# Pool scratch memset between quads of feature gathers in the edge stage

A Trainium2 kernel in raw Bass, reviewed for correctness before it was run.

## The reference

~~~python
import numpy as np
import jax
import jax.numpy as jnp
def _softmax(x, axis=-1):
    return jax.nn.softmax(x, axis=axis)
def _gelu(x):
    return jax.nn.gelu(x, approximate=True)
def _silu(x):
    return jax.nn.silu(x)
def _sigmoid(x):
    return jax.nn.sigmoid(x)
def _layernorm(x, axis=-1, eps=1e-05):
    m = jnp.mean(x, axis=axis, keepdims=True)
    v = jnp.var(x, axis=axis, keepdims=True)
    return (x - m) / jnp.sqrt(v + eps)
def _scatter_add(tgt, idx, src, axis=0):
    return tgt.at[idx].add(src)
def _segment_sum(src, seg, n):
    return jax.ops.segment_sum(src, seg, n)
kernel_name = 'mk_gnn_ffn_d1_gnn_r8_e10ea5'
def setup_inputs(seed: int=0):
    np.random.seed(seed)
    _w = jnp.asarray
    def _rec_inputs():
        import jax
        import jax.numpy as jnp
        _gk = jax.random.key(seed)
        x = -0.0001126 + 1 * jax.random.normal(jax.random.fold_in(_gk, 1), (3750, 256), jnp.float32)
        src = jax.random.randint(jax.random.fold_in(_gk, 2), (120000,), 0, 3750, jnp.int32)
        dst = jnp.minimum((3750 * jax.random.uniform(jax.random.fold_in(_gk, 3), (120000,)) ** 2.0).astype(jnp.int32), 29999)
        _o = jnp.argsort(dst, stable=True)
        src = src[_o]
        dst = dst[_o]
        edge_type_8 = jax.random.randint(jax.random.fold_in(_gk, 12), (120000,), 0, 8, jnp.int32)
        return (x, src, dst, edge_type_8)
    x, src, dst, edge_type_8 = _rec_inputs()
    def _L0_gnn_setup():
        import jax, jax.numpy as jnp
        import numpy as np
        N_NODES = 3750
        N_EDGES = 60000
        IN_FEAT = 256
        OUT_FEAT = 256
        N_RELS = 8
        N_HEADS = 4
        HEAD_DIM = OUT_FEAT // N_HEADS
        LEAKY_SLOPE = 0.2
        key = jax.random.key(seed)
        ks = jax.random.split(key, 8)
        inputs = jax.random.normal(ks[0], (N_NODES, IN_FEAT), dtype=jnp.float32)
        conv_weights = jax.random.normal(ks[1], (N_RELS, N_HEADS, IN_FEAT, HEAD_DIM), dtype=jnp.float32) * (1.0 / np.sqrt(IN_FEAT))
        attn_l = jax.random.normal(ks[2], (N_RELS, N_HEADS, HEAD_DIM), dtype=jnp.float32) * 0.1
        attn_r = jax.random.normal(ks[3], (N_RELS, N_HEADS, HEAD_DIM), dtype=jnp.float32) * 0.1
        h_bias = jax.random.normal(ks[4], (OUT_FEAT,), dtype=jnp.float32) * 0.02
        edge_src = jax.random.randint(ks[5], (N_EDGES,), 0, N_NODES, dtype=jnp.int32)
        edge_dst = jax.random.randint(ks[6], (N_EDGES,), 0, N_NODES, dtype=jnp.int32)
        edge_type = jax.random.randint(ks[7], (N_EDGES,), 0, N_RELS, dtype=jnp.int32)
        return {'inputs': inputs, 'conv_weights': conv_weights, 'attn_l': attn_l, 'attn_r': attn_r, 'h_bias': h_bias, 'edge_src': edge_src, 'edge_dst': edge_dst, 'edge_type': edge_type}
    _L0_gnn_all = _L0_gnn_setup()
    _L0_gnn_in = {k: v for k, v in _L0_gnn_all.items() if k in ('conv_weights', 'attn_l', 'attn_r', 'h_bias')}
    del _L0_gnn_all
    def _L0_ffn_setup():
        import jax, jax.numpy as jnp
        import numpy as np
        TOP_K = 2
        LN_EPS = 1e-05
        key = jax.random.key(seed)
        ks = jax.random.split(key, 8)
        B, S, D, E, H = (16, 1024, 256, 8, 1024)
        x = jax.random.normal(ks[0], (B, S, D), dtype=jnp.float32)
        Wr = jax.random.normal(ks[1], (D, E), dtype=jnp.float32) * 0.1
        br = jnp.zeros((E,), dtype=jnp.float32)
        ln_g = jnp.ones((E, D), dtype=jnp.float32)
        ln_b = jnp.zeros((E, D), dtype=jnp.float32)
        W1 = jax.random.normal(ks[2], (E, D, H), dtype=jnp.float32) * (1.0 / np.sqrt(D))
        b1 = jnp.zeros((E, H), dtype=jnp.float32)
        W2 = jax.random.normal(ks[3], (E, H, D), dtype=jnp.float32) * (1.0 / np.sqrt(H))
        b2 = jnp.zeros((E, D), dtype=jnp.float32)
        return {'x': x, 'Wr': Wr, 'br': br, 'ln_g': ln_g, 'ln_b': ln_b, 'W1': W1, 'b1': b1, 'W2': W2, 'b2': b2}
    _L0_ffn_all = _L0_ffn_setup()
    _L0_ffn_in = {k: v for k, v in _L0_ffn_all.items() if k in ('Wr', 'br', 'ln_g', 'ln_b', 'W1', 'b1', 'W2', 'b2')}
    del _L0_ffn_all
    return {'x': x, 'src': src, 'dst': dst, 'edge_type_8': edge_type_8, 'L0_gnn_conv_weights': _L0_gnn_in['conv_weights'], 'L0_gnn_attn_l': _L0_gnn_in['attn_l'], 'L0_gnn_attn_r': _L0_gnn_in['attn_r'], 'L0_gnn_h_bias': _L0_gnn_in['h_bias'], 'L0_ffn_Wr': _L0_ffn_in['Wr'], 'L0_ffn_br': _L0_ffn_in['br'], 'L0_ffn_ln_g': _L0_ffn_in['ln_g'], 'L0_ffn_ln_b': _L0_ffn_in['ln_b'], 'L0_ffn_W1': _L0_ffn_in['W1'], 'L0_ffn_b1': _L0_ffn_in['b1'], 'L0_ffn_W2': _L0_ffn_in['W2'], 'L0_ffn_b2': _L0_ffn_in['b2']}
def reference(x, src, dst, edge_type_8, L0_gnn_conv_weights, L0_gnn_attn_l, L0_gnn_attn_r, L0_gnn_h_bias, L0_ffn_Wr, L0_ffn_br, L0_ffn_ln_g, L0_ffn_ln_b, L0_ffn_W1, L0_ffn_b1, L0_ffn_W2, L0_ffn_b2):
    import jax
    import jax.numpy as jnp
    def _L0_gnn_ref(inputs, conv_weights, attn_l, attn_r, h_bias, edge_src, edge_dst, edge_type):
        import jax, jax.numpy as jnp
        import numpy as np
        N_NODES = 3750
        N_EDGES = 60000
        IN_FEAT = 256
        OUT_FEAT = 256
        N_RELS = 8
        N_HEADS = 4
        HEAD_DIM = OUT_FEAT // N_HEADS
        LEAKY_SLOPE = 0.2
        feat_all = jnp.einsum('ni,rhid->rnhd', inputs, conv_weights)
        feat_src_e = feat_all[edge_type, edge_src]
        feat_dst_e = feat_all[edge_type, edge_dst]
        el = jnp.sum(feat_src_e * attn_l[edge_type], axis=-1)
        er = jnp.sum(feat_dst_e * attn_r[edge_type], axis=-1)
        e = jax.nn.leaky_relu(el + er, negative_slope=LEAKY_SLOPE)
        m = jax.ops.segment_max(e, edge_dst, num_segments=N_NODES)
        ex = jnp.exp(e - m[edge_dst])
        denom = jax.ops.segment_sum(ex, edge_dst, num_segments=N_NODES)
        alpha = ex / denom[edge_dst]
        h = jax.ops.segment_sum(alpha[..., None] * feat_src_e, edge_dst, num_segments=N_NODES)
        h = h.reshape(N_NODES, OUT_FEAT) + h_bias
        return h
    def _L0_ffn_ref(x, Wr, br, ln_g, ln_b, W1, b1, W2, b2):
        import jax, jax.numpy as jnp
        import numpy as np
        TOP_K = 2
        LN_EPS = 1e-05
        B, S, D = x.shape
        N = B * S
        xt = x.reshape(N, D)
        logits = xt @ Wr + br
        probs = jax.nn.softmax(logits, axis=-1)
        top_p, top_idx = jax.lax.top_k(probs, TOP_K)
        weights = top_p / top_p.sum(axis=-1, keepdims=True)
        mu = xt.mean(axis=-1, keepdims=True)
        var = ((xt - mu) ** 2).mean(axis=-1, keepdims=True)
        xn = (xt - mu) * jax.lax.rsqrt(var + LN_EPS)
        xe = xn[None, :, :] * ln_g[:, None, :] + ln_b[:, None, :]
        h = jax.nn.gelu(jnp.einsum('end,edh->enh', xe, W1) + b1[:, None, :], approximate=False)
        y = jnp.einsum('enh,ehd->end', h, W2) + b2[:, None, :]
        y_tok = jnp.transpose(y, (1, 0, 2))
        sel = jnp.take_along_axis(y_tok, top_idx[:, :, None], axis=1)
        out = (weights[:, :, None] * sel).sum(axis=1)
        return out.reshape(B, S, D)
    x = x + _L0_gnn_ref(_layernorm(x, axis=-1), L0_gnn_conv_weights, L0_gnn_attn_l, L0_gnn_attn_r, L0_gnn_h_bias, src, dst, edge_type_8)
    x = x + _L0_ffn_ref(_layernorm(x, axis=-1)[None], L0_ffn_Wr, L0_ffn_br, L0_ffn_ln_g, L0_ffn_ln_b, L0_ffn_W1, L0_ffn_b1, L0_ffn_W2, L0_ffn_b2)[0]
    return x
_drawn_inputs = setup_inputs
def setup_inputs(seed=0):
    import zlib
    import numpy as np
    out = dict(_drawn_inputs(seed))
    spreads = {'L0_ffn_br': (0.0, 0.1),
     'L0_ffn_ln_g': (1.0, 0.2),
     'L0_ffn_ln_b': (0.0, 0.1),
     'L0_ffn_b1': (0.0, 0.1),
     'L0_ffn_b2': (0.0, 0.1)}
    factors = {}
    for name, (base, spread) in spreads.items():
        noise = np.random.default_rng([zlib.crc32(name.encode()), seed]).standard_normal(out[name].shape)
        drawn = base * np.exp(spread * noise) if base else spread * noise
        out[name] = jnp.asarray(drawn.astype(out[name].dtype))
    for name, factor in factors.items():
        out[name] = (out[name] * factor).astype(out[name].dtype)
    return out
~~~

## The kernel before

This version passed the check below.

Parts that the change does not touch are left out, as marked.

~~~python
from contextlib import ExitStack
import numpy as np
import concourse.bass as bass
import concourse.mybir as mybir
F32 = mybir.dt.float32
I32 = mybir.dt.int32
U32 = mybir.dt.uint32
ALU = mybir.AluOpType
ACT = mybir.ActivationFunctionType
AX = mybir.AxisListType
P = 128
N_NODES = 3750
N_EDGES = 120000
D = 256
HEADS = 4
HD = D // HEADS
RELS = 8
EXPERTS = 8
HID = 1024
TILES = -(-N_NODES // P)
ROWS = TILES * P
KD = D // P
KH = HID // P
FW = D + HEADS
UNIT = 128
BLK = 2
EBLOCKS = -(-N_EDGES // (BLK * UNIT))
CHUNK_ROWS = (EBLOCKS + 1) * BLK
PAIRS = EBLOCKS + TILES - 1
GB = 16
GU = GB * BLK
assert GU * HEADS == P
SIZES = [8] + [GB] * ((PAIRS - 18) // GB) + [10]
SHORT = GB - SIZES[0]
GROUPS = len(SIZES)
BASES = [sum(SIZES[:g]) for g in range(GROUPS)]
assert sum(SIZES) == PAIRS and all(n % 2 == 0 and 0 < n <= GB for n in SIZES)
QUAD = 4
BIG = 1.0e38
EPS = 1e-5
SLOPE = 0.2
GBUFS = 3
AHEAD = 3
LBP = 67
LBJ = EBLOCKS // LBP
assert LBP * LBJ == EBLOCKS
SLOT_TILE = 256
NODE_BUF = (GROUPS - 3) % GBUFS
assert NODE_BUF == 2
BATCHES_R = ((0, 6), (6, 16), (16, TILES))
EARLY1, EARLY2 = 5, 5
UNITS = (2 * N_NODES + EXPERTS * (P - 1)) // P
LEFT = UNITS - EARLY1 - 2 * EARLY2
N_BIG = -((EARLY1 + 2 * EARLY2 + EXPERTS - -(-2 * N_NODES // P)) // 2)
N_SMALL = LEFT - 2 * N_BIG
HALVES_OF = [1] * EARLY1 + [2] * EARLY2 + [1, 2] * 12 + [1, 2, 2] * 3
STEPS_E = len(HALVES_OF)
# ... lines 58 to 61 left out
REGION = ROWS + P
REGION_U = REGION // P
PAD_ROW = EXPERTS * REGION
NO_ROW = PAD_ROW + P
SLOTS = NO_ROW + 2 * P
IN_LAST = N_NODES - (TILES - 1) * P
W_BUFS = 3
DW = D + 2
# ... lines 70 to 73 left out
N_SLOT = max(N_BIG, N_SMALL, EARLY1, EARLY2)
C_ID, C_IOTA, C_MASKU, C_SELH, C_IOTA8, C_MASKB, C_THR, C_NUMBER, C_TILE, C_SELHT, C_TRI, C_HEAD, C_SLOT = (
    0, 128, 256, 288, 292, 300, 333, 362, 363, 392, 520, 648, 656)
C_NODE = C_SLOT + N_SLOT
C_AWAY = C_NODE + 1
C_W = C_AWAY + 2
# ... lines 80 to 105 left out
class Chain:
# ... lines 107 to 110 left out
    def __call__(self, ins):
        ins.then_inc(self.sem, 1)
        self.n += 1
        self.eng.wait_ge(self.sem, self.base + self.n)
def wait_apart(pool, sem, value, carrier):
    pool.wait_ge(sem, value)
    pool.sem_inc(carrier, 1)
def mean_var(dve, step, stats, mean, var):
    even, odd = stats[:, :, 1], stats[:, :, 4]
# ... lines 120 to 155 left out
def node_stage(nc, sb, x, conv, conv_t, attn, attn_rows, edges, numbers_dram, feats, slots_x, cst_dram, bias, xb_dram):
    with ExitStack() as ctx:
        def t(name, shape, dt=F32):
            return ctx.enter_context(nc.sbuf_tensor(name, shape, dt))
        def sem(name):
            return ctx.enter_context(nc.semaphore(name))
        W = D + 2 * HEADS
        BUFS = 3
        LEAD = 3
        BATCHES = ((0, LEAD + 1), (LEAD + 1, 14), (14, TILES))
        JOBS = [(i, pair) for pair in range(4) for i in range(LEAD)] + [(i, pair) for i in range(LEAD, TILES) for pair in range(4)]
        LAST_JOB = [max(n for n, job in enumerate(JOBS) if job[0] == i) for i in range(TILES)]
# ... lines 168 to 198 left out
        psF = ctx.enter_context(nc.psum_tensor("psF", [P, BUFS, 2, 512], F32))
        psT = ctx.enter_context(nc.psum_tensor("psT", [P, 512], F32))
        psW = ctx.enter_context(nc.psum_tensor("psW", [P, 512], F32))
# ... lines 202 to 226 left out
        COLUMNS = [PLAN0 + 7 + 4 * g for g in range(AHEAD)]
# ... lines 228 to 245 left out
        with nc.Block() as block:
# ... lines 247 to 302 left out
            @block.gpsimd
            def _(pool):
                pool.memset(acc[:], 0.0).then_inc(acc_zero, 1)
                pool.wait_ge(bias_in, 16)
                for b, (lo, hi) in enumerate(BATCHES):
                    pool.wait_ge(x_in[b], 16)
                    pool.wait_ge(std_ready, b + 1)
                    for i in range(lo, hi):
                        ins = pool.tensor_tensor(xb[:, i], xs[:, i], bias_all[:], ALU.add)
                    ins.then_inc(xb_ready, 1)
            @block.vector
# ... lines 314 to 409 left out
                    if i == LEAD + 1:
                        norms(2)
                        scales(2)
                    if i + 2 < TILES:
                        normalise(i + 2)
                    evacuate(dve, dve.tensor_copy, lambda n: not on_act(n), copied_dve, range(4 * i, 4 * i + 4))
                    if i == PLAN0 - 3:
                        count_blocks()
                    if i == PLAN0 - 1:
                        pass_pairs()
                    if i == PLAN0 + 1:
                        place_pairs()
                    if i in COLUMNS:
                        rows_of(COLUMNS.index(i))
                    if i - 1 in COLUMNS:
                        columns_of(COLUMNS.index(i - 1))
            @block.scalar
            def _(act):
                def deviation(b):
                    lo, hi = BATCHES[b]
                    act.wait_ge(var_ready, b + 1)
                    act.activation(std[:, lo:hi], std[:, lo:hi], ACT.Sqrt, bias=eps[:]).then_inc(std_ready, 1)
                def turned(i):
                    act.wait_ge(xT_ready, i + 1)
                    act.copy(xT[:, i % LEAD].rearrange("p k c -> p (k c)"), psT[:, 0:D]).then_inc(xT_copied, 1)
                deviation(0)
                turned(0)
                turned(1)
                for n in range(4 * LEAD):
                    evacuate(act, act.copy, on_act, copied_act, [n])
                    if n == 0:
                        turned(2)
                    if JOBS[n] == (0, 3):
                        turned(3)
                deviation(1)
                for i in range(LEAD, TILES):
                    if i > LEAD:
                        turned(i)
                    if i == LEAD + 1:
                        deviation(2)
                    evacuate(act, act.copy, on_act, copied_act, range(4 * i, 4 * i + 4))
            @block.tensor
            def _(pe):
                def turn(i):
                    pe.wait_ge(xh_ready, i + 1)
                    if i >= 1:
                        pe.wait_ge(xT_copied, i)
                    for k in range(KD):
                        ins = pe.transpose(psT[:, k * P:(k + 1) * P], xh[:, i % 2, k * P:(k + 1) * P], ident)
                    ins.then_inc(xT_ready, 1)
                def fold():
                    pe.wait_ge(wt_in, 16 * KD)
                    for k in range(KD):
                        for r in range(2):
                            at = k * 16 + r * 2 * HEADS
                            for c in range(KD):
                                ins = pe.matmul(psW[:, at:at + 2 * HEADS], wt[:, c, r, k * P:(k + 1) * P],
                                                attn_d[:, c, 2 * r:2 * r + 2].rearrange("p a h -> p (a h)"),
                                                start=c == 0, stop=c == KD - 1)
                    ins.then_inc(fold_ready, 1)
                def features(n):
                    i, pair = JOBS[n]
                    if n >= BUFS:
                        if on_act(n - BUFS):
                            pe.wait_ge(copied_act, act_done(n - BUFS))
                        else:
                            pe.wait_ge(copied_dve, dve_done(n - BUFS))
                    for j in range(2):
                        for k in range(KD):
                            ins = pe.matmul(psF[:, n % BUFS, j, 0:W], xT[:, i % LEAD, k], wext[:, k, 2 * pair + j],
                                            start=k == 0, stop=k == KD - 1)
                    ins.then_inc(pair_ready, 1)
                pe.wait_ge(attn_ready, 1)
                fold()
                turn(0)
                turn(1)
                for n in range(4 * LEAD):
                    i, pair = JOBS[n]
                    if i == 0:
                        pe.wait_ge(w_in[pair], 16 * KD)
                        pe.wait_ge(w_ready, pair + 1)
                    if pair == 0:
                        pe.wait_ge(xT_copied, i + 1)
                    features(n)
                    if n == 0:
                        turn(2)
                    if JOBS[n] == (0, 3):
                        turn(3)
                for i in range(LEAD, TILES):
                    pe.wait_ge(xT_copied, i + 1)
                    for pair in range(4):
                        features(4 * i + pair)
                        if pair == 0 and i - 1 in COLUMNS:
                            g = COLUMNS.index(i - 1)
                            pe.wait_ge(rows_ready, g + 1)
                            for k in range(3):
                                ins = pe.transpose(psW[:, k * P:(k + 1) * P], rows[:, k], ident)
                            ins.then_inc(rowsT_ready, 1)
                        if pair == 1 and i + 1 < TILES:
                            turn(i + 1)
                    if i == PLAN0 - 2:
                        pe.wait_ge(counts_ready, 1)
                        pe.matmul(psW[0:steps, 0:2], belows[:], ones[:, 0:2], start=True, stop=True).then_inc(counted, 1)
                    if i == PLAN0:
                        pe.wait_ge(passed_ready, 1)
                        pe.matmul(psW[:, 0:GROUPS * GB], ones[0:steps, :], passed[:], start=True, stop=True).then_inc(placed, 1)
def edge_stage(nc, sb, edges, feats, xb, wr, br):
    with ExitStack() as ctx:
        def t(name, shape, dt=F32):
            return ctx.enter_context(nc.sbuf_tensor(name, shape, dt))
        def psum(name, shape):
            return ctx.enter_context(nc.psum_tensor(name, shape, F32))
        def sem(name):
            return ctx.enter_context(nc.semaphore(name))
        cst, acc, er_sb, pair_tile, pair_row = sb["cst"], sb["acc"], sb["er"], sb["pair_tile"], sb["pair_row"]
        ident = cst[:, C_ID:C_ID + P]
        iota = cst[:, C_IOTA:C_IOTA + P]
        masku = cst[:, C_MASKU:C_MASKU + GU]
        selh = cst[:, C_SELH:C_SELH + HEADS]
        selht = cst[0:HEADS, C_SELHT:C_SELHT + P]
        meta = t("meta", [P, 3 * UNIT], I32)
        rows = t("rows", [P, 3, UNIT])
        reset, cat, idxT, ndlT, typeT = sb["reset"], sb["cat"], sb["idxT"], sb["ndlT"], sb["typeT"]
        gath = sb["gath"]
        hot = t("hot", [P, GBUFS, GU, P])
        hotT = t("hotT", [P, 2, QUAD * P])
        er_all = t("er_all", [P, GU * RELS * HEADS // 2])
        er_e = t("er_e", [P, GU, HEADS])
        e_sb = t("e_sb", [P, 2, P])
        seg = t("seg", [P, 2, UNIT])
        dn = t("dn", [P, UNIT])
        spread = t("spread", [P, 5, GU])
        lv = t("lv", [HEADS, 8, GU + 1])
        yz = t("yz", [HEADS, 2, GU])
        first_hot = t("first_hot", [HEADS, P])
        phi_log = t("phi_log", [HEADS, 1])
        phi_diag = t("phi_diag", [HEADS, HEADS])
        yz_all = t("yz_all", [P, 2, GU])
        yz_col = t("yz_col", [P, 2])
        phi = t("phi", [P, HEADS])
        BANKS = 4
        psOT = psum("psOT", [P, 512])
        psE = psum("psE", [P, 512])
        psS = psum("psS", [P, 512])
        psA = psum("psA", [P, 512])
        psP = psum("psP", [P, BANKS, 512])
        S_ET, S_LV, S_YZ, S_PHI, S_DT = 0, 128, 288, 352, 356
        SLOTS_Q = GU // QUAD
        LAG = 3
        PQ = QUAD // BLK
        meta_in = sem("meta_in")
        gath_in = [sem(f"gath_in{r}") for r in range(GBUFS)]
        rows_ready, rowsT_ready, idx_ready = sem("rows_ready"), sem("rowsT_ready"), sem("idx_ready")
        hot_ready, hotT_ready, hotT_copied, er_done = sem("hot_ready"), sem("hotT_ready"), sem("hotT_copied"), sem("er_done")
        e_ready, eT_ready, spread_ready, lv_ready = sem("e_ready"), sem("eT_ready"), sem("spread_ready"), sem("lv_ready")
        yz_ready, yzT_ready, dn_ready, dnT_ready = sem("yz_ready"), sem("yzT_ready"), sem("dn_ready"), sem("dnT_ready")
        exp_ready, scaled, sum_ready, sum_used = sem("exp_ready"), sem("scaled"), sem("sum_ready"), sem("sum_used")
        scaled_act = sem("scaled_act")
        squared, picked = sem("squared"), sem("picked")
        v_step = sem("v_step_edges")
        carrier = sem("carrier")
        def quads(g):
            if not isinstance(g, int):
                return SLOTS_Q
            return SIZES[g] // PQ if 0 <= g < GROUPS else 0
        def pairs_before(g):
            return BASES[g] if isinstance(g, int) else g * GB - SHORT
        def quads_before(g):
            return BASES[g] // PQ if isinstance(g, int) else g * SLOTS_Q - SHORT // PQ
        def bank(g, b, r):
            return ((BASES[g] if isinstance(g, int) else GB * r - SHORT) + b) % BANKS
        def landed(g, r, n):
            if isinstance(g, int):
                return 16 * BLK * sum(SIZES[r:g + 1:GBUFS])
            return 16 * BLK * GB * (n + 1) - (16 * BLK * SHORT if r == 0 else 0)
        def freed(g, j):
            if isinstance(g, int):
                return BASES[g - GBUFS] + min(PQ * j + PQ, SIZES[g - GBUFS])
            return pairs_before(g - GBUFS) + PQ * j + PQ
        def tiles_of(engine, g, j, n):
            numbers = pair_tile[0:1, bass.ds(g, 1), PQ * j:PQ * (j + n)].rearrange("a g b -> a (g b)")
            return nc.values_load_multi_w_load_instructions(
                numbers, engines=(engine,), min_val=0, max_val=TILES - 1,
                skip_runtime_bounds_check_because="a pair's tile is a count of TILES - 1 comparisons")[1]
        def each_period(eng, body, first, last_loop):
            for g in range(first):
                body(g, g % GBUFS, g // GBUFS)
            loops = (last_loop + 1 - first) // GBUFS
            with eng.Fori(0, loops) as i:
                for k in range(first, first + GBUFS):
                    body(i * GBUFS + k, k % GBUFS, i + k // GBUFS)
            for g in range(first + GBUFS * loops, GROUPS + 1):
                body(g, g % GBUFS, g // GBUFS)
        def there(g):
            return not isinstance(g, int) or 0 <= g < GROUPS
        LAST_LOOP = GROUPS - 4
        LAST, LAST2 = GROUPS - 1, GROUPS - 2
        ACT_SCALES = [(LAST2, j) for j in range(3, SIZES[LAST2] // PQ)] + [(LAST, j) for j in range(2, SIZES[LAST] // PQ, 2)]
        ACT_Q = (6, 7)
        ACT_AT = {quad: n + 1 + (LAST2 - 1) * len(ACT_Q) for n, quad in enumerate(ACT_SCALES)}
        def by_act(g, j):
            if isinstance(g, int) and (g == 0 or g >= LAST2):
                return (g, j) in ACT_AT
            return j in ACT_Q
        def act_scaled(g, j):
            if isinstance(g, int) and g >= LAST2:
                return ACT_AT[g, j]
            return g * len(ACT_Q) - (len(ACT_Q) - ACT_Q.index(j) - 1)
        def scaled_quads(g, j):
            if isinstance(g, int) and g == 0:
                return j + 1
            if not isinstance(g, int) or g < LAST2:
                return g * (SLOTS_Q - len(ACT_Q)) - (SHORT // PQ - len(ACT_Q) + sum(q <= j for q in ACT_Q) - j - 1)
            return quads_before(g) + j + 1 - (LAST2 - 1) * len(ACT_Q) - sum(quad <= (g, j) for quad in ACT_SCALES)
        with nc.Block() as block:
            @block.sync
            def _(sp):
                load_records(nc, sp, sb, edges, meta, AHEAD, meta_in)
                def period(g, r, n):
                    if there(g + AHEAD + 1):
                        sp.wait_ge(rows_ready, g + 1)
                        load_records(nc, sp, sb, edges, meta, g + AHEAD + 1, meta_in)
                each_period(sp, period, 2, GROUPS - AHEAD - 2)
                sp.dma_start(sb["wr_sb"][:], wr.rearrange("(k p) e -> p k e", p=P)).then_inc(sb["small_in"], 16)
                sp.dma_start(sb["br_all"][:], br.to_broadcast([P, EXPERTS])).then_inc(sb["small_in"], 16)
                sp.wait_ge(sum_ready, BASES[LAST2])
                sp.wait_ge(gath_in[LAST % GBUFS], landed(LAST, LAST % GBUFS, 0))
                x_tiles = xb.rearrange("(t p) f -> p t f", p=P)
                for b, (lo, hi) in enumerate(BATCHES_R):
                    sp.dma_start(rows_of_nodes(sb)[:, lo:hi], x_tiles[:, lo:hi]).then_inc(sb["x_in"][b], 16)
            @block.gpsimd
            def _(pool):
                def gather_features(g, r, n):
                    if not there(g):
                        return
                    if not isinstance(g, int) or g >= AHEAD:
                        wait_apart(pool, idx_ready, g - (AHEAD - 1), carrier)
                    for j in range(quads(g)):
                        if not isinstance(g, int) or g >= GBUFS:
                            wait_apart(pool, sum_ready, freed(g, j), carrier)
                        for u in range(j * QUAD, (j + 1) * QUAD):
                            pool.indirect_dma_start(gath[:, r, u], None, feats,
                                                    bass.IndirectOffsetOnAxis(ap=idxT[:, r, u:u + 1], axis=0)).then_inc(gath_in[r], 16)
                each_period(pool, gather_features, GBUFS + 1, GROUPS - 2)
            @block.vector
            def _(dve):
                step = Chain(dve, v_step)
                def meta_rows(g, r):
                    dve.wait_ge(meta_in, 16 * GB * (g - (AHEAD - 1)))
                    records_to_rows(dve, sb, meta, rows, g, rows_ready, g - (AHEAD - 1))
                    step(record_marks(dve, sb, rows, g, r))
                    scale_marks(dve, sb, r)
                def meta_columns(g, r):
                    dve.wait_ge(rowsT_ready, g - (AHEAD - 1))
                    step(type_column(dve, sb, psS, r))
                    index_columns(dve, sb, psS, r).then_inc(idx_ready, 1)
                def pick_right(g, r, b):
                    half = GU // 2
                    units = half if not isinstance(g, int) or g else SIZES[0] * BLK
                    us = slice(b * half, b * half + units)
                    dve.wait_ge(er_done, quads_before(g) + min(quads(g), (b + 1) * SLOTS_Q // 2))
                    all4 = er_all[:, 0:units * RELS * HEADS].rearrange("p (u h r) -> p u h r", u=units, r=RELS)
                    step(dve.tensor_tensor(all4, psE[:, 0:units * RELS * HEADS].rearrange("p (u h r) -> p u h r", r=RELS, h=HEADS),
                                           typeT[:, r, us].unsqueeze(2).to_broadcast([P, units, HEADS, RELS]), ALU.mult))
                    dve.tensor_reduce(er_e[:, us], all4, AX.X, ALU.add).then_inc(picked, 1)
                    if b == 0:
                        dve.wait_ge(picked, g * 2 + 1)
                def logits(g, r, n):
                    dve.wait_ge(picked, g * 2 + 2)
                    dve.wait_ge(gath_in[r], landed(g, r, n))
                    e0 = e_sb[:, 0].rearrange("p (u h) -> p u h", h=HEADS)
                    step(dve.tensor_tensor(e0, gath[:, r, :, D:FW], er_e[:], ALU.add))
                    dve.scalar_tensor_tensor(e_sb[:, 1], e_sb[:, 0], SLOPE, e_sb[:, 0], ALU.mult, ALU.max).then_inc(e_ready, 1)
                def chunk_maxima(g, r):
                    fwd, bwd = reset[:, r, 0:UNIT], reset[:, r, UNIT:0:-1]
                    dve.wait_ge(eT_ready, g + 1)
                    step(dve.tensor_tensor_scan(seg[:, 0], fwd, psS[:, S_ET:S_ET + UNIT], -BIG, ALU.add, ALU.max))
                    step(dve.tensor_tensor_scan(seg[:, 1, ::-1], bwd, seg[:, 0, ::-1], -BIG, ALU.add, ALU.max))
                    step(dve.tensor_copy(cat[:, r, 0:2], seg[:, 1, 0:UNIT:UNIT - 1]))
                    dve.tensor_tensor(spread[:], cat[:, r].unsqueeze(2).to_broadcast([P, 5, GU]),
                                      masku.unsqueeze(1).to_broadcast([P, 5, GU]), ALU.mult).then_inc(spread_ready, 1)
                def chain_maxima(g):
                    lf, ll, kf, kl, fp = (psS[0:HEADS, S_LV + k * GU:S_LV + (k + 1) * GU] for k in range(5))
                    k_last, r_last = lv[:, 0], lv[:, 1]
                    go_on, no_go, single, both, m_first, tail = (lv[:, k] for k in range(2, 8))
                    used = SIZES[g] * BLK if isinstance(g, int) else GU
                    dve.wait_ge(lv_ready, g + 1)
                    step(dve.tensor_copy(k_last[:, 1:GU + 1], kl))
                    dve.tensor_scalar(first_hot[:], iota[0:HEADS, :], fp[:, 0:1], None, ALU.is_equal)
                    step(dve.tensor_tensor(go_on[:, 0:GU], kf, k_last[:, 0:GU], ALU.is_equal))
                    dve.tensor_tensor(single[:, 0:GU], kf, k_last[:, 1:GU + 1], ALU.is_equal)
                    step(dve.tensor_scalar(no_go[:, 0:GU], go_on[:, 0:GU], 1.0, BIG, ALU.subtract, ALU.mult))
                    step(dve.tensor_scalar(single[:, 0:GU], single[:, 0:GU], 1.0, BIG, ALU.subtract, ALU.mult))
                    step(dve.tensor_tensor(both[:, 0:GU], no_go[:, 0:GU], single[:, 0:GU], ALU.min))
                    step(dve.tensor_tensor_scan(r_last[:, 1:GU + 1], both[:, 0:GU], ll, r_last[:, 0:1], ALU.add, ALU.max))
                    step(dve.tensor_tensor(m_first[:, 0:GU], r_last[:, 0:GU], no_go[:, 0:GU], ALU.add))
                    step(dve.tensor_tensor(m_first[:, 0:GU], m_first[:, 0:GU], lf, ALU.max))
                    dve.tensor_copy(tail[:, GU - 1:GU], r_last[:, GU:GU + 1])
                    step(dve.tensor_tensor(tail[:, 0:GU - 1], m_first[:, 1:GU], no_go[:, 1:GU], ALU.add))
                    step(dve.tensor_tensor(tail[:, 0:GU - 1], tail[:, 0:GU - 1], r_last[:, 1:GU], ALU.max))
                    step(dve.tensor_tensor_scan(yz[:, 1, ::-1], both[:, GU:0:-1], tail[:, GU - 1::-1], -BIG, ALU.add, ALU.max))
                    step(dve.tensor_tensor(yz[:, 0], yz[:, 1], single[:, 0:GU], ALU.add))
                    step(dve.tensor_tensor(yz[:, 0], yz[:, 0], m_first[:, 0:GU], ALU.max))
                    step(dve.tensor_tensor(phi_log[:], r_last[:, 0:1], yz[:, 0, 0:1], ALU.subtract))
                    step(dve.tensor_tensor(phi_log[:], phi_log[:], go_on[:, 0:1], ALU.mult))
                    dve.tensor_scalar(phi_diag[:], ident[0:HEADS, 0:HEADS], phi_log[:], None, ALU.mult).then_inc(yz_ready, 1)
                    dve.tensor_copy(k_last[:, 0:1], k_last[:, used:used + 1])
                    step(dve.tensor_copy(r_last[:, 0:1], r_last[:, used:used + 1]))
                def shifts(g, r):
                    fwd, bwd = reset[:, r, 0:UNIT], reset[:, r, UNIT:0:-1]
                    dve.wait_ge(yzT_ready, g + 1)
                    step(dve.tensor_tensor(yz_all[:], psS[:, S_YZ:S_YZ + 2 * GU].rearrange("p (y u) -> p y u", y=2),
                                           masku.unsqueeze(1).to_broadcast([P, 2, GU]), ALU.mult))
                    step(dve.tensor_reduce(yz_col[:], yz_all[:], AX.X, ALU.add))
                    step(dve.tensor_tensor_scan(seg[:, 0], fwd, seg[:, 1], yz_col[:, 0:1], ALU.add, ALU.max))
                    step(dve.tensor_tensor_scan(seg[:, 1, ::-1], bwd, seg[:, 0, ::-1], yz_col[:, 1:2], ALU.add, ALU.max))
                    dve.tensor_tensor(dn[:], psS[:, S_ET:S_ET + UNIT], seg[:, 1], ALU.subtract).then_inc(dn_ready, 1)
                def load_tiles(g, j, n=2):
                    if j >= quads(g):
                        return [None] * n
                    at = [acc[:, bass.ds(d, 1), :].rearrange("p a w -> p (a w)") for d in tiles_of(mybir.EngineType.DVE, g, j, n)]
                    return [at[PQ * k:PQ * k + PQ] for k in range(n)]
                def scale(g, r, j):
                    if j >= quads(g) or by_act(g, j):
                        return
                    feat = gath[:, r, j * QUAD:(j + 1) * QUAD, 0:D].rearrange("p u (h d) -> p u h d", h=HEADS)
                    alpha = psA[:, r * P + j * QUAD * HEADS:r * P + (j + 1) * QUAD * HEADS].rearrange("p (u h) -> p u h", h=HEADS)
                    dve.tensor_tensor(feat, feat, alpha.unsqueeze(3).to_broadcast([P, QUAD, HEADS, HD]),
                                      ALU.mult).then_inc(scaled, 1)
                def add(g, j, r, into):
                    if j >= quads(g):
                        return
                    for b in range(PQ * j, PQ * j + PQ):
                        dve.wait_ge(sum_ready, pairs_before(g) + b + 1)
                        dve.tensor_tensor(into[b % PQ], into[b % PQ], psP[:, bank(g, b, r), 0:FW], ALU.add).then_inc(sum_used, 1)
                        dve.wait_ge(sum_used, pairs_before(g) + b + 1)
                def carry_over(g, into):
                    dve.tensor_tensor(into[:, D:FW], into[:, D:FW], phi[:], ALU.mult)
                    feat = into[:, 0:D].rearrange("p (h d) -> p h d", h=HEADS)
                    step(dve.tensor_tensor(feat, feat, phi[:].unsqueeze(2).to_broadcast([P, HEADS, HD]), ALU.mult))
                dve.memset(lv[:, 0, 0:1], -1.0)
                step(dve.memset(lv[:, 1, 0:1], -BIG))
                step(dve.memset(lv[:, 5, GU:GU + 1], 0.0))
                used = SIZES[0] * BLK
                assert used <= GU // 2
                dve.memset(gath[:, 0, used:, D:FW], 0.0)
                dve.memset(er_e[:, used:], 0.0)
                pick_right(0, 0, 0)
                dve.sem_inc(picked, 1)
                logits(0, 0, 0)
                STEPS = 29
                prologue = []
                def last_period(g, r, ra):
                    a = g - 1
                    chunk_maxima(g, r)
                    sums3, = load_tiles(a, 3, 1)
                    sums4, sums5 = load_tiles(a, 4)
                    add(a, 3, ra, sums3)
                    chain_maxima(g)
                    add(a, 4, ra, sums4)
                    sums6, sums7 = load_tiles(a, 6)
                    shifts(g, r)
                    add(a, 5, ra, sums5)
                    add(a, 6, ra, sums6)
                    sums0, sums1 = load_tiles(g, 0)
                    dve.wait_ge(exp_ready, g + 1)
                    scale(g, r, 0)
                    scale(g, r, 1)
                    add(a, 7, ra, sums7)
                    carry_over(g, sums0[0])
                    add(g, 0, r, sums0)
                    scale(g, r, 3)
                    add(g, 1, r, sums1)
                    scale(g, r, 5)
                    for j in range(2, SLOTS_Q, 2):
                        for k, sums in enumerate(load_tiles(g, j)):
                            add(g, j + k, r, sums)
                def period(g, r, n):
                    if not there(g):
                        return
                    if isinstance(g, int) and g == LAST:
                        last_period(g, r, (r - 1) % GBUFS)
                        return
                    if not isinstance(g, int) or 1 <= g <= LAST_LOOP + 1:
# ... lines 794 to 904 left out
            def _(pe):
# ... lines 906 to 926 left out
                def right_logits(g, j):
                    if not 0 <= j < quads(g):
                        return
                    W = RELS * HEADS
# ... lines 931 to 1031 left out
def route_expert_stage(nc, sb, experts1, experts2, b2, slots_x, out):
    with ExitStack() as ctx:
        def t(name, shape, dt=F32):
            return ctx.enter_context(nc.sbuf_tensor(name, shape, dt))
        def sem(name):
            return ctx.enter_context(nc.semaphore(name))
        NB = len(BATCHES_R)
        SIZE = [hi - lo for lo, hi in BATCHES_R]
        BT = max(SIZE)
        E = EXPERTS
        N = STEPS_E
        HALVES = SLOT_TILE // P
        BANKS = 4
        RING = 6
# ... lines 1046 to 1095 left out
        AT_H = 2 * HALVES * DW
        AT_X = AT_H + 2 * KH * SLOT_TILE
        AT_Y = AT_X + 2 * KD * SLOT_TILE
# ... lines 1099 to 1103 left out
        psX = ctx.enter_context(nc.psum_tensor("psX", [P, 2, 512], F32))
        psH = ctx.enter_context(nc.psum_tensor("psH", [P, BANKS, 512], F32))
        psY = ctx.enter_context(nc.psum_tensor("psY", [P, 2, 512], F32))
        ROUTING = 4
# ... lines 1108 to 1158 left out
        with nc.Block() as block:
# ... lines 1160 to 1221 left out
            def _(pool):
                tile_of_batch = [b for b in range(NB) for _ in range(SIZE[b])]
                def scatter(n):
                    b = tile_of_batch[n]
                    wait_apart(pool, xn_ready, n + 1, carrier)
                    if n == BATCHES_R[b][0]:
                        wait_apart(pool, slots_ready, b + 1, carrier)
                    for k in range(2):
                        pool.indirect_dma_start(slots_x, bass.IndirectOffsetOnAxis(ap=slot_i[:, k, n:n + 1], axis=0),
                                                xn[:, n, k], None).then_inc(scattered[b], 16)
                def add(n):
                    if n == 0:
                        pool.wait_ge(out_stored[0], 16)
                    if n == FIRST2:
                        pool.wait_ge(out_stored[1], 16)
                    if n == FIRST3:
                        pool.wait_ge(out_stored[2], 32)
                    if n > 0:
                        pool.wait_ge(y_added[1 - n % 2], added_before[1 - n % 2][n] * 16)
                    for j in range(HALVES_OF[n]):
                        wait_apart(pool, y_scaled, halves_before[n] + j + 1, carrier)
                        pool.indirect_dma_start(out, bass.IndirectOffsetOnAxis(ap=node[:, n % RING, j], axis=0), yrow[:, n % 2, j], None,
                                                compute_op=ALU.add).then_inc(y_added[n % 2], 16)
                pool.memset(ones[:], 1.0).then_inc(ones_ready, 1)
                for b in range(NB):
                    ins = pool.memset(keep[b][:, :, 1:], 1.0)
                for b in range(NB):
                    ins = pool.memset(keep[b][:, :, 0:1], 0.0)
                ins.then_inc(keep_ready, 1)
                ADDS_AFTER = {10: [0], 13: [1], 15: [2], 18: [3], 22: [4]}
# ... lines 1252 to 1257 left out
                for q in range(2):
                    pool.wait_ge(y_added[q], added_before[q][N] * 16)
            @block.tensor
            def _(pe):
# ... lines 1262 to 1672 left out
def build(nc, ins, out):
    feats = nc.dram_tensor("feats", (ROWS * RELS, FW), F32, kind="Internal").ap()
    slots_x = nc.dram_tensor("slots_x", (SLOTS, DW), F32, kind="Internal").ap()
    xb = nc.dram_tensor("xb", (ROWS, D), F32, kind="Internal").ap()
    with ExitStack() as ctx:
        def keep(name, shape, dt=F32):
            return ctx.enter_context(nc.sbuf_tensor(name, shape, dt))
# ... lines 1680 to 1698 left out
        sb["small_in"] = ctx.enter_context(nc.semaphore("small_in"))
        sb["x_in"] = [ctx.enter_context(nc.semaphore(f"x_in_r{b}")) for b in range(len(BATCHES_R))]
        edge_stage(nc, sb, ins["edges"], feats, xb, ins["wr"], ins["br"])
        route_expert_stage(nc, sb, ins["experts1"], ins["experts2"], ins["b2"], slots_x, out)
def kernel(x, src, dst, edge_type_8, L0_gnn_conv_weights, L0_gnn_attn_l, L0_gnn_attn_r, L0_gnn_h_bias, L0_ffn_Wr,
# ... lines 1704 to 1736 left out
    ins = {name: nc.dram_tensor(f"in_{name}", a.shape, mybir.dt.from_np(a.dtype), kind="ExternalInput").ap()
           for name, a in arrays.items()}
    out = nc.dram_tensor("out", (ROWS + P, D), F32, kind="ExternalOutput").ap()
# ... lines 1740 to 1743 left out
~~~

## The change

The Pool queue issues the edge stage's indirect feature gathers in quads, up to eight quads per group. The change allocates a small SBUF tensor, `pause`, and has Pool clear it after each quad. This puts an ordinary engine instruction between bursts of descriptor generation and spaces the gathers out. The data path, the index columns and the semaphore counts are meant to stay as they were.

~~~diff
--- before.py
+++ after.py
@@ -546,8 +546,9 @@
         phi_diag = t("phi_diag", [HEADS, HEADS])
         yz_all = t("yz_all", [P, 2, GU])
         yz_col = t("yz_col", [P, 2])
         phi = t("phi", [P, HEADS])
+        pause = t("pause", [P, 1])
         BANKS = 4
         psOT = psum("psOT", [P, 512])
         psE = psum("psE", [P, 512])
         psS = psum("psS", [P, 512])
@@ -649,8 +650,9 @@
                             wait_apart(pool, sum_ready, freed(g, j), carrier)
                         for u in range(j * QUAD, (j + 1) * QUAD):
                             pool.indirect_dma_start(gath[:, r, u], None, feats,
                                                     bass.IndirectOffsetOnAxis(ap=idxT[:, r, u:u + 1], axis=0)).then_inc(gath_in[r], 16)
+                        pool.memset(pause[:], 0.0)
                 each_period(pool, gather_features, GBUFS + 1, GROUPS - 2)
             @block.vector
             def _(dve):
                 step = Chain(dve, v_step)
~~~

## The check

The check is the build for the chip, then a run in the instruction-level simulator with its race detector on. The run must end, and the outputs must be finite and agree with the reference within bounds. The ways it can end:

A. it passes
B. a data race: two accesses to the same memory (SBUF, PSUM or DRAM) that nothing orders, a PSUM bank conflict among them
C. a semaphore race: a wait that different increments can meet, or an increment or clear that is not ordered with a wait and can change what the wait sees
D. deadlock or hang: instructions wait on each other for ever, whether the build finds the cycle, the simulator stops, or the run times out
E. NaN or inf turns up in an output or on the way
F. wrong values: finite, but they differ from the reference by more than the check allows
G. a read of memory that was never written or still holds another tile's data, or an access out of bounds
H. the build refuses the kernel: no space, an operand or instruction that the hardware rules do not allow, or a check of the builder such as low-precision accumulation
I. the chip stops the program with an error

## The review, before the run

**Results.** `pause` is written by Pool only and read by nobody. It feeds neither `gath`, `idxT` nor any output, so wrong values or NaN would need an allocation overlap. It is never read, so no uninitialised read is possible. `[P, 1]` F32 is a legal memset on Pool, and it is SBUF, not PSUM.

**Semaphore counts.** The memset carries no `then_inc`. `gath_in[r]` still gets 16 per gather, with four gathers per quad, so `landed` is unchanged. For group 0 that is 4 quads × 4 × 16 = 256, which equals `16 * BLK * SIZES[0]`. `carrier` still only counts up and is not waited on in the shown code. Safe.

**Waits and deadlock.** `wait_apart` ends in `pool.sem_inc(carrier, 1)`, so its wait is not moved onto the memset. The memset depends on no other engine, so it adds no cycle. Sharing an SBUF port with DVE can delay it but not block it for ever. Inside `Fori` it has a static address and no register operand.

**Space.** The large per-partition tensors are:
- `gath`: 3·32·260·4 = 99,840 B
- `hot`: 49,152 B
- `acc`: about 31,200 B
- the other edge tensors: about 15 KB
- the kept constants, `er`, the pair tables and the marks: about 16 KB

That totals about 211 KB. The Trainium skill's SBUF page gives about 208 KiB usable, or 212,992 B. It is tight, but four bytes, or one aligned slot, probably fit. Several kept allocations are not shown, so a small chance of refusal remains.

**Reuse after the stage.** The address of `pause` is released when `edge_stage` ends and may go to a tensor of `route_expert_stage`. The last memset signals nothing, so only the block's closing barrier orders it. Other engine instructions rely on that barrier too, so this is probably safe.

**Reuse inside the stage: the doubtful place.** Every `pool.memset(pause[:], 0.0)` writes the same 4 bytes in all 128 partitions. Groups 0, 1 and 2 have g < AHEAD and g < GBUFS, so neither `wait_apart` runs. Pool issues 4 + 8 + 8 = 20 memsets separated only by `indirect_dma_start` calls. No memset increments a semaphore and Pool never waits for one to finish.

Later groups wait on `idx_ready` and `sum_ready`. Those come from DVE and PE, and neither follows from a memset's completion.

For dependent DVE operations the kernel does not rely on program order alone. `Chain` increments and then waits on the same engine for dependent DVE operations. `add` waits on `sum_used` after each accumulation.

On Pool, the routing stage initialises `keep[b][:, :, 1:]` and `keep[b][:, :, 0:1]` as disjoint pieces, so no two unsynchronised Pool writes overlap there. In the visible code, the new memset is the first Pool write to repeat on the same bytes with no wait between.

The Trainium skill's GPSIMD reference says consecutive Pool instructions are no barrier between the Q7 cores, and that completion gates only what waits on the semaphore. On the chip each core rewrites its own 16 partitions with the same zero, so the overlap is harmless.

A detector that asks for completion before a conflicting access would still report write against write, as early as the first two quads of group 0. A detector that accepts in-order writes of one engine would let it pass. PE accumulation shows that such repeated writes are accepted at least for matmuls, so this stays uncertain.

**Least trust:** the repeated, unsignalled write to the single `pause` buffer. A `then_inc` and a wait before the next memset would settle it.

Chances: A 38%, B 48%, C 2%, D 3%, E 1%, F 1%, G 1%, H 5%, I 1%.

Forecast: B

## The result

The version failed with a data race.

~~~text
RaceCondition: Single-core race (core 0)
WRITE(pause) without proper synchronization with prior op WRITE(pause) which is Pool instruction #41, but this WRITE is only synchronized with Pool instructions through #36.
Prior Instruction I-4435 :  PL Memset out=[dt.float32@pause_set:[[1, 128], [1, 1]]] mode=Const constant=0 
Current Instruction I-4448 :  PL Memset out=[dt.float32@pause_set:[[1, 128], [1, 1]]] mode=Const constant=0 
~~~

## The repair

A later version passed the same check. Against the failing version:

~~~diff
--- before.py
+++ after.py
@@ -541,19 +541,18 @@
         spread = t("spread", [P, 5, GU])
         lv = t("lv", [HEADS, 8, GU + 1])
         yz = t("yz", [HEADS, 2, GU])
         first_hot = t("first_hot", [HEADS, P])
         phi_log = t("phi_log", [HEADS, 1])
         phi_diag = t("phi_diag", [HEADS, HEADS])
         yz_all = t("yz_all", [P, 2, GU])
         yz_col = t("yz_col", [P, 2])
         phi = t("phi", [P, HEADS])
-        pause = t("pause", [P, 1])
         BANKS = 4
         psOT = psum("psOT", [P, 512])
         psE = psum("psE", [P, 512])
         psS = psum("psS", [P, 512])
         psA = psum("psA", [P, 512])
         psP = psum("psP", [P, BANKS, 512])
         S_ET, S_LV, S_YZ, S_PHI, S_DT = 0, 128, 288, 352, 356
         SLOTS_Q = GU // QUAD
         LAG = 3
@@ -645,19 +644,19 @@
                         return
                     if not isinstance(g, int) or g >= AHEAD:
                         wait_apart(pool, idx_ready, g - (AHEAD - 1), carrier)
                     for j in range(quads(g)):
                         if not isinstance(g, int) or g >= GBUFS:
                             wait_apart(pool, sum_ready, freed(g, j), carrier)
                         for u in range(j * QUAD, (j + 1) * QUAD):
                             pool.indirect_dma_start(gath[:, r, u], None, feats,
                                                     bass.IndirectOffsetOnAxis(ap=idxT[:, r, u:u + 1], axis=0)).then_inc(gath_in[r], 16)
-                        pool.memset(pause[:], 0.0)
+                        pool.engine_nop()
                 each_period(pool, gather_features, GBUFS + 1, GROUPS - 2)
             @block.vector
             def _(dve):
                 step = Chain(dve, v_step)
                 def meta_rows(g, r):
                     dve.wait_ge(meta_in, 16 * GB * (g - (AHEAD - 1)))
                     records_to_rows(dve, sb, meta, rows, g, rows_ready, g - (AHEAD - 1))
                     step(record_marks(dve, sb, rows, g, r))
                     scale_marks(dve, sb, r)
~~~

## Which parts matter

Each of these was run through the same check:

- only the part of the repair at lines 654 to 654 (from `pool.memset(pause[:], 0.0)`) of the failing version: passed the check

## Why

The fault is the added line `pool.memset(pause[:], 0.0)`, placed after each quad of gathers, together with its one unbuffered target, `pause = t("pause", [P, 1])`. Every execution writes the same bytes in all 128 partitions. The memset has no `then_inc`, and no line makes Pool wait for one memset to finish before it issues the next.

The places that could have ordered the writes do not:

- The four `indirect_dma_start` calls between two memsets increment `gath_in[r]`, and Pool waits on `gath_in` nowhere in `gather_features`.
- For groups 0, 1 and 2 both `wait_apart` calls are skipped, since `g >= AHEAD` and `g >= GBUFS` are false with both constants 3. Group 0 alone has 8 pairs, so 4 quads and 4 memsets; the first three groups have 4 + 8 + 8 = 20.
- From group 3 on, Pool waits on `idx_ready` and `sum_ready`. Those are raised for work done on other engines, and no memset raises a semaphore that could lead to them.

The detector states this. It names two `PL Memset` instructions with identical output, `pause_set:[[1, 128], [1, 1]]`. The earlier one is "Pool instruction #41", and the later one "is only synchronized with Pool instructions through #36". It therefore does not take program order on Pool as proof that the first write has landed.

The numbers suggest which pair it is. If gathers count as Pool instructions, one unwaited quad is four gathers and a memset, five in all. Then #37 to #40 are the first four gathers, #41 is the first memset, and #36 is the last Pool instruction already ordered before the stage's gathers. This fits the first two quads of group 0. It is an inference, because the full list of earlier Pool instructions is not printed. The explanation does not depend on it, since neighbouring memsets in groups 0 to 2 all lack a wait.

The repair replaces the memset by `pool.engine_nop()` and deletes the `pause` allocation. The run with only the replacement passed, so that line alone removes the failure. Deleting `pause` is tidying: an allocated tensor that nobody touches cannot race.

The replacement is a true removal within the program's rules. An instruction with no output puts no write between the gathers, so there is nothing left to order. No ordering was added; the write could simply be dropped, because the value of `pause` was never used.

A memset with a `then_inc` on its own semaphore, and a Pool wait on it before the next memset, should also order the writes. That is not run, and it would make Pool wait for each memset to complete.

The evidence does not settle whether either filler instruction improves the pace of the gathers. No timing is shown. It also does not show whether the detector would have reported further pairs, since it names only one.

## On a chip

Probably only the checker objects: every memset writes the same zero to the same bytes, and nothing reads `pause` within the stage. This rests on the code and on the Trainium skill's GPSIMD Engine Reference, by which each Q7 core handles its own 16 partitions of every instruction; no chip run is shown.

## The review in hindsight

The review named the cause and chose the right letter. The deciding step was to list the three groups in which neither `wait_apart` runs, count 4 + 8 + 8 = 20 memsets, and note that "No memset increments a semaphore and Pool never waits for one to finish." It also saw that the later waits on `idx_ready` and `sum_ready` do not follow from a memset's completion. Its guess of "as early as the first two quads of group 0" fits the numbers in the message.

What held the forecast to 48% was the open question of whether the detector accepts in-order writes by one engine. The comparison "PE accumulation shows that such repeated writes are accepted at least for matmuls" was weak support for passing, since matmuls that accumulate into PSUM are a different case from two plain SBUF writes on Pool. Nearer evidence stood in the same kernel, and the review cited it but gave it too little weight: `Chain` and the `sum_used` waits in `add` make DVE wait on its own semaphore before touching bytes it has just written.

## What to carry to other kernels

When a filler or pacing instruction is added to a queue, look at its output operand: a dummy write to one fixed buffer is still a write, and repeating it on Pool without a wait on the previous one was reported here as a race, although both writes came from one engine and stored the same constant. By the GPSIMD reference named above, completion gates what waits on the instruction's semaphore and does not hold back the next Pool instruction, so check whether a wait from which the first write's completion follows, or an explicit drain, lies between two repetitions; a wait on other work from which it does not follow does not count. If the value is never used, an instruction with no output avoids this write-against-write conflict; here `engine_nop` passed.
